# A change to a kernel

A Trainium2 kernel in raw Bass. Each change is traced through the code before it is run; then its result is given, and at the end why.

## The inputs

From the reference program:

~~~python
kernel_name = 'mk_gnn_ffn_d1_gnn_r16_d39c63'
~~~

The reference program's inputs, by name, type and shape:

~~~text
x: float32 [6250, 256]
src: int32 [100000]
dst: int32 [100000]
L0_gnn_W: float32 [256, 256]
L0_gnn_att_src: float32 [8, 32]
L0_gnn_att_dst: float32 [8, 32]
L0_gnn_bias: float32 [256]
L0_gnn_W_res: float32 [256, 256]
L0_gnn_ln1_g: float32 [256]
L0_gnn_ln1_b: float32 [256]
L0_gnn_ln2_g: float32 [256]
L0_gnn_ln2_b: float32 [256]
L0_gnn_ffn_w1: float32 [256, 1024]
L0_gnn_ffn_b1: float32 [1024]
L0_gnn_ffn_w2: float32 [1024, 256]
L0_gnn_ffn_b2: float32 [256]
L0_ffn_Wr: float32 [256, 8]
L0_ffn_br: float32 [8]
L0_ffn_ln_g: float32 [8, 256]
L0_ffn_ln_b: float32 [8, 256]
L0_ffn_W1: float32 [8, 256, 1024]
L0_ffn_b1: float32 [8, 1024]
L0_ffn_W2: float32 [8, 1024, 256]
L0_ffn_b2: float32 [8, 256]
~~~

## The kernel

This version passes the check below. Parts that the changes do not touch are left out, as marked.

~~~python
from contextlib import ExitStack
import concourse.bass as bass
from concourse import mybir
F32 = mybir.dt.float32
I32 = mybir.dt.int32
BF16 = mybir.dt.bfloat16
U32 = mybir.dt.uint32
F32R = mybir.dt.float32r
ALU = mybir.AluOpType
ACT = mybir.ActivationFunctionType
AX = mybir.AxisListType
P = 128
BIG = 1.0e30
EPS = 1e-5
SLOPE = 0.2
def build(nc, x, src, dst, gW, att_src, att_dst, g_bias, gW_res, ln1_g, ln1_b, ln2_g, ln2_b,
          f_w1, f_b1, f_w2, f_b2, Wr, br, ln_g, ln_b, W1, b1, W2, b2, out):
    N, D = x.shape
    HEADS, HD = att_src.shape
    HID = f_w1.shape[1]
    E = Wr.shape[1]
    KC = D // P
    MC = HID // P
    NT = -(-N // P)
    NB = -(-NT // 4)
    EB = 256
    NEB = dst.shape[0] // EB
    WIN = NT + 1
    GS = 8
    NG = -(-(NEB + NT - 1) // GS)
    NSTEP = NG * GS
    NK = -(-NSTEP // P)
    GT = 2 * GS
    HC = HD + 1
    AGG = HEADS * HC
    ROW = AGG + HEADS
    WROW = ROW + HEADS
# ... lines 38 to 40 left out
    CAP = -(-N // SLOT) * SLOT + SLOT
# ... lines 42 to 46 left out
    with ctx:
        pe, dve, act, pool, sp = nc.tensor, nc.vector, nc.scalar, nc.gpsimd, nc.sync
        def sem(name):
            return ctx.enter_context(nc.semaphore(name))
# ... lines 51 to 71 left out
        PIECE = 512
        NPIECE = 2 * WSZ // PIECE
        split_w = dram("split_w", [E + 1, 2, 2, P, WSZ])
        bank = [ctx.enter_context(nc.psum_tensor(f"bank{i}", [P, 512], F32)) for i in range(8)]
        def keep(name, shape, dt=F32):
            return ctx.enter_context(nc.sbuf_tensor(name, shape, dt))
# ... lines 78 to 81 left out
        ones = keep("ones", [P, P])
# ... lines 83 to 94 left out
        win_mem = keep("win_mem", [P, WIN * WROW])
        win = cut(win_mem, 0, WIN, WROW)
        early = ExitStack()
        def sb1(name, shape, dt=F32):
            return early.enter_context(nc.sbuf_tensor(name, shape, dt))
        OH0 = NGB * GT * ROW
        OT0 = OH0 + 2 * GT * P
        edge_mem = sb1("edge_mem", [P, OT0 + 2 * GT * P])
        def part(offset, *shape):
            return cut(edge_mem, offset, *shape)
        def half_part(offset):
            return part(offset, GT * P // 2).bitcast(BF16).rearrange("p (t n) -> p t n", n=P)
        gath = [part(i * GT * ROW, GT, ROW) for i in range(NGB)]
        onehot = [part(OH0 + i * GT * P, GT, P) for i in range(2)]
        onehot16 = [half_part(OT0 + i * GT * P // 2) for i in range(2)]
        onehot_t = [half_part(OT0 + (2 + i) * GT * P // 2) for i in range(2)]
        o = 2 * GT * ROW
        xs = [part(o + i * 4 * D, 4, D) for i in range(3)]
        o += 12 * D
        xnT = [part(o + i * KC * 512, KC, 512) for i in range(2)]
        o += 2 * KC * 512
        Wc = part(o, KC, D + 2 * HEADS)
        o += KC * (D + 2 * HEADS)
        att = part(o, 2, D)
        att_tmp = part(o + 2 * D, D)
        assert o + 3 * D <= OH0 and KC * P == D
        src_col = sb1("src_col", [P, NK * P, 2], I32)
        dst_col = sb1("dst_col", [P, NK * P, 2])
        last_col = sb1("last_col", [P, NK * P, 2])
# ... lines 124 to 129 stand in the diff
        Wres = sb1("Wres", [P, KC, D])
        bias_row = sb1("bias_row", [1, D])
        xn_in, res_out = [[sb1(f"{n}{i}", [P, D]) for i in range(2)] for n in ("xn_in", "res_out")]
        PB0 = OH0
        first = part(PB0, NEB).bitcast(I32)
        first_w = part(PB0 + 400, NEB)
        iota_b = part(PB0 + 800, 400).bitcast(I32)
        le = part(PB0 + 1200, NEB)
        rows_i = part(PB0 + 1600, NK, EB).bitcast(I32)
        rows_s = part(PB0 + 1600 + NK * EB, NK, EB)
        rows_d = part(PB0 + 1600 + 2 * NK * EB, NK, EB + 2)
# ... lines 141 to 146 stand in the diff
        kcol = sb1("kcol", [P, NK], I32)
        iota_col = sb1("iota_col", [P, 1])
        tk_i = sb1("tk_i", [P, NK], I32)
        iota_i = part(OT0 + 2 * GT * P - P, P).bitcast(I32)
        seg_new = [sb1(f"seg_new{i}", [HEADS * GS, EB]) for i in range(2)]
        seg_last = [sb1(f"seg_last{i}", [HEADS * GS, EB]) for i in range(2)]
        seg_max = sb1("seg_max", [HEADS * GS, EB])
        asrc = sb1("asrc", [P, 2, GS, HEADS])
        cand = sb1("cand", [P, 2, GS, 3, HEADS + 1], BF16)
# ... lines 156 to 161 stand in the diff
        max_sum = sb1("max_sum", [P, GS, HEADS + 1])
        rest = sb1("rest", [P, GS, 2 * HEADS])
        shift0 = sb1("shift0", [P, GS, HEADS])
        absent = sb1("absent", [P, GS])
        exponent = sb1("exponent", [P, GT + GS, HEADS])
        score, scale_arg = exponent[:, 0:GT, :], exponent[:, GT:GT + GS, :]
        piece_full = [sb1(f"piece_full{i}", [P, PIECE]) for i in range(2)]
        piece_hi, piece_lo = ([sb1(f"piece_{n}{i}", [P, PIECE], F32R) for i in range(2)] for n in ("hi", "lo"))
# ... lines 170 to 185 left out
        def sb2(name, shape, dt=F32):
            return middle.enter_context(nc.sbuf_tensor(name, shape, dt))
        BUF = GT * ROW
# ... lines 189 to 227 left out
        def sb3(name, shape, dt=F32):
            return late.enter_context(nc.sbuf_tensor(name, shape, dt))
# ... lines 230 to 253 left out
        pool_const, dve_const, dve_step, act_step, pool_step = (
            sem(n) for n in ("pool_const", "dve_const", "dve_step", "act_step", "pool_step"))
# ... lines 256 to 259 left out
        x_turned, xnT_ready = sem("x_turned"), sem("xnT_ready")
        h_made, h_kept, table_written = sem("h_made"), sem("h_kept"), sem("table_written")
        turned_stored = [sem(f"turned_stored{i}") for i in range(2)]
        res_consts, res_made, res_kept = sem("res_consts"), sem("res_made"), sem("res_kept")
        xn_loaded, residual_written = [[sem(f"{n}{i}") for i in range(2)] for n in ("xn_loaded", "residual_written")]
# ... lines 265 to 270 stand in the diff
        seg_loaded = [sem(f"seg_loaded{i}") for i in range(2)]
        oh_ready, oht_ready, oh_wide = sem("oh_ready"), sem("oht_ready"), sem("oh_wide")
        oht_step = sem("oht_step")
        places_loaded = [sem(f"places_loaded{i}") for i in range(2)]
        asrc_ready, asrc_turned = sem("asrc_ready"), sem("asrc_turned")
# ... lines 276 to 279 left out
        scale_taken, parts_ready = sem("scale_taken"), sem("parts_ready")
# ... lines 281 to 286 left out
        def nodes_sp():
# ... lines 288 to 290 left out
            for s, vec in enumerate((att_src, att_dst)):
                sp.dma_start(att[:, s, :], vec.rearrange("h d -> (h d)").unsqueeze(0).to_broadcast([P, D])).then_inc(const_loaded, 16)
# ... lines 293 to 312 left out
        def store_table(b):
            n = tiles_of(b)
            sp.wait_ge(h_kept, 4 * b + n)
            sp.wait_ge(win_set, 2)
            sp.dma_start(node_table[rows_of(b), :].rearrange("(t p) c -> p t c", p=P),
                         win[:, 4 * b:4 * b + n, 0:ROW]).then_inc(table_written, 16)
# ... lines 319 to 321 left out
        def load_x(b):
# ... lines 323 to 329 left out
            if n > 1:
                sp.dma_start(buf[:, 0:n - 1, :], x[4 * b * P:(NT - 1) * P, :].rearrange("(t p) d -> p t d", p=P)).then_inc(x_loaded[b % 3], 16)
            sp.dma_start(buf[0:last_rows, n - 1, :], x[(NT - 1) * P:N, :]).then_inc(x_loaded[b % 3], 16)
# ... lines 333 to 335 left out
        def step(ins):
            ins.then_inc(dve_step, 1)
            dve_steps[0] += 1
            return dve_steps[0]
# ... lines 340 to 355 left out
        def nodes_dve():
# ... lines 357 to 361 left out
            dve.memset(win[:, :, 0:AGG].rearrange("p w (h c) -> p w h c", c=HC)[:, :, :, HD:HC], 1.0).then_inc(win_set, 1)
            dve.wait_ge(win_set, 1)
            dve.memset(win[:, NT, :], 0.0).then_inc(win_set, 1)
# ... lines 365 to 393 left out
        def node_stats(b):
# ... lines 395 to 403 left out
            dve.tensor_scalar(mv[:, 0:n, 1], mv[:, 0:n, 1], 1.0 + EPS, EPS * EPS, ALU.mult, ALU.add).then_inc(stats_ready, 1)
# ... lines 405 to 411 left out
        def nodes_pool():
            pool.memset(ident[:, :], 0.0).then_inc(pool_const, 1)
            pool.memset(ones[:, :], 1.0).then_inc(pool_const, 1)
# ... lines 415 to 419 left out
            pool.iota(fill_id[:, :], pattern=[[1, 2]], base=NT * P, channel_multiplier=2).then_inc(pool_const, 1)
# ... lines 421 to 431 left out
        def nodes_pe():
            pe.wait_ge(pool_const, 7)
            for i in range(NB + 2):
# ... lines 435 to 444 left out
                if i >= 2:
# ... lines 446 to 448 left out
                    for j in range(tiles_of(b)):
                        w = 4 * b + j
                        if w >= 3:
                            pe.wait_ge(h_kept, w - 2)
# ... lines 453 to 456 left out
        def nodes_act():
            for i in range(NB + 2):
# ... lines 459 to 469 left out
                if i >= 2:
                    b = i - 2
                    act.wait_ge(win_set, 2)
                    for j in range(tiles_of(b)):
# ... lines 474 to 477 left out
                        act.copy(win[:, w, AGG:WROW], bank[2 + w % 3][:, D:D + 2 * HEADS]).then_inc(h_kept, 1)
        dst_rows = dst.rearrange("(b e) -> b e", e=EB)
        src_rows = src.rearrange("(b e) -> b e", e=EB)
        COLS = (7, 8, 10)
# ... lines 482 to 496 left out
        def prep_pool(i):
# ... lines 498 to 500 left out
            if i in GATHER_AT:
                pool.wait_ge(steps_located, 1)
                half = -(-NK // 2)
                for c in (range(half), range(half, NK))[GATHER_AT.index(i)]:
                    at = bass.IndirectOffsetOnAxis(ap=tk_i[:, c:c + 1], axis=0)
                    pool.indirect_dma_start(rows_i[:, c, :], None, dst_rows, at).then_inc(rows_gathered, 16)
                    pool.indirect_dma_start(rows_s[:, c, :].bitcast(I32), None, src_rows, at).then_inc(rows_gathered, 16)
        def prep_pe(i):
            if i == 0:
                pe.wait_ge(firsts_ready, 1)
                pe.wait_ge(pool_const, 7)
                pe.matmul(bank[7][:, 0:NEB], ones[0:1, :], first_w[0:1, :], start=True, stop=True).then_inc(firsts_spread, 1)
            if i == 4:
                pe.wait_ge(steps_located, 2)
# ... lines 515 to 520 stand in the diff
                else:
                    pe.wait_ge(src_as_float, 1)
                at = COLS.index(i)
                for j in range(2):
                    if at >= 1:
                        pe.wait_ge(cols_copied, 2 * (at - 1) + j + 1)
                    for c in range(NK):
                        source = (src_f[:, c, j * P:(j + 1) * P], rows_d[:, c, 1 + j * P:1 + (j + 1) * P],
                                  rows_n[:, c, j * P:(j + 1) * P])[at]
                        ins = pe.transpose(bank[5 + j][:, c * P:(c + 1) * P], source, ident[:, :])
                    ins.then_inc(cols_turned, 1)
        def prep_dve(i):
            if i == 0:
# ... lines 534 to 537 left out
                t = step(dve.tensor_scalar(first_w[0:1, :], first[0:1, :], float(NT - 1), None, ALU.min))
# ... lines 539 to 541 left out
                dve.tensor_tensor(first_w[0:1, :], first_w[0:1, :], iota_b[0:1, 0:NEB], ALU.add).then_inc(firsts_ready, 1)
            if i in COUNT_AT:
# ... lines 544 to 549 left out
                for c in (range(half), range(half, NK))[COUNT_AT.index(i)]:
                    t = step(dve.tensor_scalar(le, bank[7][:, 0:NEB], kf[:, c:c + 1], None, ALU.is_le))
                    dve.wait_ge(dve_step, t)
                    t = step(dve.tensor_reduce(tf[:, c:c + 1], le, AX.X, ALU.add))
                    dve.wait_ge(dve_step, t)
            if i == COUNT_AT[1]:
                t = step(dve.tensor_scalar(tf, tf, -1.0, None, ALU.add))
                dve.wait_ge(dve_step, t)
                dve.tensor_copy(tk_i[:, :], tf).then_inc(steps_located, 1)
                t = step(dve.tensor_tensor(wf, kf, tf, ALU.subtract))
                dve.wait_ge(dve_step, t)
                dve.tensor_scalar(kf, wf, float(P), None, ALU.mult).then_inc(steps_located, 1)
                dve.wait_ge(steps_located, 2)
# ... lines 563 to 570 stand in the diff
                for k in range(1, GS):
                    t = step(dve.tensor_single_scalar(win_delta[:, :, k], win_delta[:, :, k], 3 + 3 * k, ALU.logical_shift_left))
# ... lines 573 to 578 stand in the diff
                dve.wait_ge(dve_step, t)
                for c in range(NK):
                    t = step(dve.tensor_scalar(rows_d[:, c, 1:EB + 1], rows_i[:, c, :], kf[:, c:c + 1], None, ALU.subtract))
                dve.wait_ge(dve_step, t)
                dve.tensor_copy(src_f, rows_s.bitcast(I32)).then_inc(src_as_float, 1)
                dve.tensor_copy(rows_p, rows_d[:, :, 1:EB + 1]).then_inc(places_made, 1)
                for c in range(NK):
                    t = step(dve.tensor_tensor(rows_n[:, c, :], rows_d[:, c, 1:EB + 1], rows_d[:, c, 0:EB], ALU.not_equal))
                dve.wait_ge(dve_step, t)
                dve.tensor_scalar(rows_n, rows_n, -BIG, None, ALU.mult).then_inc(new_ready, 1)
            if i in COLS:
                target = (src_col, dst_col, last_col)[COLS.index(i)]
                for j in range(2):
                    dve.wait_ge(cols_turned, 2 * COLS.index(i) + j + 1)
                    dve.tensor_copy(target[:, :, j], bank[5 + j][:, 0:NK * P]).then_inc(cols_copied, 1)
            if i == 9:
                dve.wait_ge(steps_stored, 16)
                for c in range(NK):
                    ins = dve.tensor_tensor(rows_n[:, c, :], rows_d[:, c, 1:EB + 1], rows_d[:, c, 2:EB + 2], ALU.not_equal)
                ins.then_inc(last_ready, 1)
        b_asrc, b_cand = bank[0], bank[0]
        EW, MW = 3 * 2 * HEADS, 3 * (HEADS + 1)
        E_CUT = 512 // EW
        edge_banks = ((bank[1], 0, 0, E_CUT), (bank[7], 0, E_CUT, GT))
        MS0 = (GT - E_CUT) * EW
        assert MS0 + GS * MW <= 512
# ... lines 605 to 628 left out
        def load_piece(i):
            e, which, q = piece_at(i)
            columns = (HID, D)[which]
            whole, part = (1, columns // PIECE) if columns >= PIECE else (PIECE // columns, 1)
            at, width = q // part * whole, min(columns, PIECE)
            if i >= 2:
                sp.wait_ge(piece_low, i - 1)
            sp.dma_start(piece_full[i % 2][:, :].rearrange("p (k c) -> p k c", k=whole),
                         W_pieces[which][e][:, at:at + whole, q % part * width:(q % part + 1) * width]).then_inc(piece_loaded[i % 2], 16)
# ... lines 638 to 647 left out
        def high_piece(i):
# ... lines 649 to 652 left out
            act.copy(piece_hi[i % 2][:, :], piece_full[i % 2][:, :]).then_inc(piece_high, 1)
# ... lines 654 to 677 left out
        def edges_sp():
            sp.dma_start(br_b[:, :], br.unsqueeze(0).to_broadcast([P, E])).then_inc(small_loaded, 16)
# ... lines 680 to 691 left out
            sp.dma_start(bias_row[:, :], g_bias.unsqueeze(0)).then_inc(res_consts, 16)
# ... lines 693 to 699 left out
            for g in range(NG):
# ... lines 701 to 707 left out
                sp.dma_start(seg_new[g % 2][:, :], step_new[r, :].unsqueeze(1).to_broadcast([GS, HEADS, EB])).then_inc(seg_loaded[g % 2], 16)
                sp.dma_start(seg_last[g % 2][:, :], step_last[r, :].unsqueeze(1).to_broadcast([GS, HEADS, EB])).then_inc(seg_loaded[g % 2], 16)
                if g >= 2:
                    sp.wait_ge(edge_vals, g - 1)
                sp.dma_start(onehot_t[g % 2].rearrange("p t n -> p (t n)"),
                             step_place[r, :].rearrange("k e -> (k e)").unsqueeze(0).to_broadcast([P, GS * EB])).then_inc(places_loaded[g % 2], 16)
                next_residual(g - 2)
            next_residual(NG - 2)
            next_residual(NG - 1)
# ... lines 717 to 723 left out
        def next_residual(w):
            if 0 <= w < NT:
                store_residual(w)
                if w + 2 < NT:
                    load_xn(w + 2)
        def residual_product(w):
# ... lines 730 to 736 left out
            pe.matmul(b_res, ones[0:1, :], bias_row[0:1, :], start=False, stop=True).then_inc(res_made, 1)
        def keep_residual(w):
            act.wait_ge(res_made, w + 1)
            if w >= 2:
# ... lines 741 to 746 stand in the diff
            act.wait_ge(place_rows_stored, 16)
            for g in range(-1, NG + 1):
                n = g + 1
                if n < NG:
# ... lines 751 to 754 left out
                    act.copy(asrc[:, :, :, :], gb[:, :, :, AGG:ROW].rearrange("p k j h -> p j k h")).then_inc(asrc_ready, 1)
# ... lines 756 to 764 left out
                    act.activation(o16, o16, ACT.Relu, scale=-1.0, bias=ones[:, 0:1]).then_inc(oh_ready, 1)
                    oht = onehot_t[n % 2].rearrange("p t n -> p (t n)")
                    act.wait_ge(places_loaded[n % 2], 16 * (n // 2 + 1))
                    act.activation(oht, oht, ACT.Abs, scale=-1.0, bias=iota_col[:, 0:1]).then_inc(oht_step, 1)
                    for i in pieces_of(n):
# ... lines 770 to 775 stand in the diff
                    values = b_cand[:, EB:EB + P].rearrange("p (j k h) -> p j k h", j=2, k=GS)
                    if n >= 1:
                        act.wait_ge(maxima_made, n)
                    act.copy(cand[:, :, :, 0, HEADS:HEADS + 1],
                             last_col[:, n * GS:(n + 1) * GS, :].rearrange("p k j -> p j k").unsqueeze(3))
                    act.wait_ge(cand_turned, n + 1)
                    act.copy(cand[:, :, :, 0, 0:HEADS], values).then_inc(cand_high, 1)
                if 0 <= g < NG:
                    act.wait_ge(scale_taken, g + 1)
# ... lines 785 to 789 left out
                if n < NG:
                    act.wait_ge(cand_left, n + 1)
                    act.copy(cand[:, :, :, 1, 0:HEADS], cand_rest[:, :, :, :]).then_inc(cand_middle, 1)
                if 0 <= g < NG:
                    act.wait_ge(oh_ready, g + 1)
# ... lines 795 to 800 stand in the diff
            pe.wait_ge(h_kept, NT)
            pe.wait_ge(xnT_ready, KC * NB)
            pe.wait_ge(dve_const, 3)
            for g in range(-1, NG + 1):
                n = g + 1
                if g >= 1:
                    for k in range(GS):
                        sum_step(g - 1, k)
                        if k == 1 and g - 1 < NT:
                            residual_product(g - 1)
                if n < NG:
# ... lines 812 to 817 left out
                if 0 <= g < NG:
# ... lines 819 to 844 left out
        def sum_step(g, k):
            at = g * GS + k
            pe.wait_ge(weighted, NM * g + piece_of(2 * k + 1) + 1)
            pe.wait_ge(oh_wide, g + 1)
            if at >= 3:
                pe.wait_ge(added, at - 2)
            for j in range(2):
                ins = pe.matmul(bank[4 + at % 3][:, 0:AGG], onehot[g % 2][:, 2 * k + j, :], gath[g % NGB][:, 2 * k + j, 0:AGG],
                                start=(j == 0), stop=(j == 1))
            ins.then_inc(summed, 1)
        def edges_dve():
            words = {}
            def window(g, k):
                if g not in words:
                    words[g] = dve.value_load(win_word[0:1, g:g + 1], min_val=0, max_val=(1 << 27) - 1)
                w = words[g] & 63
                if k:
                    w = w + ((words[g] >> (3 + 3 * k)) & 7)
                return nc.s_assert_within(w, 0, WIN - 1, skip_runtime_bounds_check_because="a step's window is at most WIN - 1")
            def node_chain(g):
                ms = max_sum[:, :, :]
                window(g, 0)
                dve.wait_ge(maxima_made, g + 1)
                dve.tensor_reduce(ms, b_ms.rearrange("p (k i c) -> p k c i", i=3, c=HEADS + 1), AX.X, ALU.add).then_inc(maxima_read, 1)
# ... lines 869 to 894 stand in the diff
                t = step(dve.scalar_tensor_tensor(shift0[:, :, :], old[:, :, 0:HEADS], SLOPE, old[:, :, 0:HEADS], ALU.mult, ALU.max))
                yield
                dve.wait_ge(dve_step, t)
                t = step(dve.tensor_copy(parts[:, :, 0, :], nodeval[:, :, :]))
                if g >= 1:
                    dve.wait_ge(weights_ready, g)
                dve.tensor_tensor(scale_arg, shift0[:, :, :], nodeval[:, :, HEADS:2 * HEADS], ALU.subtract).then_inc(scale_taken, 1)
                yield
                dve.wait_ge(dve_step, t)
                t = step(dve.tensor_tensor(rest[:, :, :], nodeval[:, :, :], parts[:, :, 0, :], ALU.subtract))
                yield
                dve.wait_ge(dve_step, t)
                t = step(dve.tensor_copy(parts[:, :, 1, :], rest[:, :, :]))
                yield
                dve.wait_ge(dve_step, t)
                dve.tensor_tensor(parts[:, :, 2, :], rest[:, :, :], parts[:, :, 1, :], ALU.subtract).then_inc(parts_ready, 1)
            def messages(g, m):
                first_, end = PIECES_M[m]
                r = slice(first_, end)
                rows_ = gath[g % NGB][:, r, 0:AGG].rearrange("p t (h c) -> p t h c", c=HC)
                dve.wait_ge(weights_ready, g + 1)
                dve.tensor_tensor(rows_, rows_, wgt[:, r, :].unsqueeze(3).to_broadcast([P, end - first_, HEADS, HC]), ALU.mult).then_inc(weighted, 1)
            dve.memset(cand[:, :, :, 1:3, HEADS:HEADS + 1], 0.0).then_inc(edge_setup, 1)
            dve.wait_ge(table_written, n_table)
            dve.wait_ge(steps_stored, 32)
            dve.wait_ge(dve_step, dve_steps[0])
            for g in range(-1, NG + 1):
                n = g + 1
                if g >= 0:
                    small = node_chain(g) if g < NG else iter(())
                    next(small, None)
                    for k in range(GS if g >= 1 else 0):
                        p, at = g - 1, (g - 1) * GS + k
# ... lines 928 to 930 left out
                        w = window(p, k)
                        acc = win[:, w, 0:AGG]
                        acc_h = acc.rearrange("p (h c) -> p h c", c=HC)
                        dve.wait_ge(weights_ready, p + 1)
                        if at:
                            dve.wait_ge(added, at)
                        t_scaled = step(dve.tensor_tensor(acc_h, acc_h, scale[:, k, :].unsqueeze(2).to_broadcast([P, HEADS, HC]), ALU.mult))
                        next(small, None)
                        dve.wait_ge(dve_step, t_scaled)
                        dve.wait_ge(summed, at + 1)
                        dve.tensor_tensor(acc, acc, bank[4 + at % 3][:, 0:AGG], ALU.add).then_inc(added, 1)
# ... lines 942 to 944 left out
                if n < NG:
# ... lines 946 to 951 left out
                    dve.tensor_tensor_scan(seg_max[:, :], seg_new[n % 2][:, :], b_asrc[0:HEADS * GS, 0:EB], -BIG, ALU.add, ALU.max).then_inc(scanned, 1)
                    dve.wait_ge(scanned, n + 1)
                    dve.tensor_tensor(seg_max[:, :], seg_max[:, :], seg_last[n % 2][:, :], ALU.mult).then_inc(masked, 1)
# ... lines 955 to 1028 left out
        def layer_sp():
            pieces_stored(sp, N_PIECES)
            sp.wait_ge(summed, GS * (NG - 3))
            for i, to in enumerate((fw1_hi, fw1_lo)):
                sp.dma_start(to.rearrange("p a b -> p (a b)").bitcast(F32), split_w[E, 0, i, :, :]).then_inc(w1_loaded, 16)
            sp.wait_ge(summed, GS * (NG - 2))
            for i, to in enumerate((fw2_hi, fw2_lo)):
                sp.dma_start(to.rearrange("p a b -> p (a b)").bitcast(F32), split_w[E, 1, i, :, :]).then_inc(w2_loaded, 16)
            sp.wait_ge(summed, GS * (NG - 1))
            sp.dma_start(g2_row, ln2_g.unsqueeze(0).to_broadcast([P, D])).then_inc(layer_vectors, 16)
# ... lines 1039 to 1041 left out
            sp.wait_ge(added, GS * NG)
            sp.dma_start(cst, f_b2.unsqueeze(0).to_broadcast([P, D])).then_inc(layer_vectors, 16)
            sp.dma_start(ln2_b_row, ln2_b.unsqueeze(0).to_broadcast([P, D])).then_inc(layer_vectors, 16)
            sp.wait_ge(filling_ready, 1)
            sp.dma_start(out[NT * P:, :].rearrange("(p i) c -> p i c", i=2), filling[:, :, 0:D]).then_inc(filled_sp, 16)
# ... lines 1047 to 1056 left out
        def load_residual(b):
# ... lines 1058 to 1060 left out
            if b == 0:
                sp.wait_ge(residual_written[0], 16 * ((NT + 1) // 2))
                sp.wait_ge(residual_written[1], 16 * (NT // 2))
            sp.dma_start(res_in[i][:, 0:n, :], residual[batch_rows(b), :].rearrange("(t p) d -> p t d", p=P)).then_inc(res_loaded[i], 16)
        def load_rows(b):
# ... lines 1066 to 1072 left out
            if n > 1:
                sp.dma_start(x_in[i][:, 0:n - 1, :], x[tiles_before(b) * P:(NT - 1) * P, :].rearrange("(t p) d -> p t d", p=P)).then_inc(rows_loaded[i], 16)
            sp.dma_start(x_in[i][0:last_rows, n - 1, :], x[(NT - 1) * P:N, :]).then_inc(rows_loaded[i], 16)
        def row_loads(b):
            return 16 * (b // 2 + 1) + (16 if b == NB - 1 and batch_tiles(b) > 1 else 0)
        def layer_act():
            act.wait_ge(small_loaded, 16 * n_small)
            act.wait_ge(added, GS * NG)
# ... lines 1081 to 1124 left out
        def copy_zT(b):
# ... lines 1126 to 1128 left out
            for k in range(KC):
                act.wait_ge(z_turned, KC * b + k + 1)
                act.copy(zT[:, k, 0:n * P], z_bank(b, k)[:, 0:n * P]).then_inc(zT_ready, 1)
# ... lines 1132 to 1155 left out
        def layer_pool_program():
            pool.wait_ge(added, GS * NG)
# ... lines 1158 to 1160 left out
            pool.iota(ids[:, :], pattern=[[P, NT]], base=0, channel_multiplier=1).then_inc(layer_pool, 1)
# ... lines 1162 to 1181 left out
        def dispatch(b):
# ... lines 1183 to 1185 left out
            for j in range(batch_tiles(b)):
                w = tiles_before(b) + j
                r = P if w < NT - 1 else last_rows
                for s_ in range(2):
                    pool.indirect_dma_start(
                        expert_rows, bass.IndirectOffsetOnAxis(ap=pos[0:r, b % 2, j, s_:s_ + 1], axis=0),
                        win[0:r, w, 0:XROW], None).then_inc(dispatched[b % 2], 16)
        def layer_pe():
            pe.wait_ge(small_loaded, 16 * n_small)
            pe.wait_ge(added, GS * NG)
# ... lines 1196 to 1214 left out
        def hid_product(b, m):
            n, at = batch_tiles(b), MC * b + m
# ... lines 1217 to 1263 left out
        def logits(b):
# ... lines 1265 to 1267 left out
            for j in range(batch_tiles(b)):
                for k in range(KC):
                    ins = pe.matmul(bank[6][:, j * E:(j + 1) * E], zT[:, k, j * P:(j + 1) * P], wr_sb[:, k, :],
                                    start=(k == 0), stop=(k == KC - 1))
            ins.then_inc(logits_made, 1)
        def count_places(b):
# ... lines 1274 to 1277 left out
            for j in range(n):
                for i in range(j + 1):
                    pe.matmul(bank[6][:, j * E:(j + 1) * E], (tri16 if i == j else ones16)[:, :], both[:, i, :],
                              start=(i == 0), stop=(i == j))
            for i in range(n):
                ins = pe.matmul(bank[6][:, 4 * E:5 * E], ones16[:, :], both[:, i, :], start=(i == 0), stop=(i == n - 1))
            ins.then_inc(counted, 1)
# ... lines 1285 to 1290 stand in the diff
            def row_stats(b, which, first_, end):
                stats, mv, _ = norm_bufs[which]
                for j in range(first_, end):
                    t = step(dve.bn_stats(stats[:, j, :], rows[b % 4][:, j, :]))
                dve.wait_ge(dve_step, t)
# ... lines 1296 to 1299 left out
            def merge(b):
                n, i, r = batch_tiles(b), b % 2, rows[b % 4]
                wv = win[:, tiles_before(b):tiles_before(b) + n, 0:AGG].rearrange("p t (h c) -> p t h c", c=HC)
                rv = r[:, 0:n, :].rearrange("p t (h d) -> p t h d", d=HD)
                v(dve.reciprocal(rec[:, 0:n, :].unsqueeze(3), wv[:, :, :, HD:HC]))
# ... lines 1305 to 1307 left out
                v(dve.tensor_tensor(rv, wv[:, :, :, 0:HD], rec[:, 0:n, :].unsqueeze(3).to_broadcast([P, n, HEADS, HD]), ALU.mult))
                yield
                dve.wait_ge(res_loaded[i], 16 * (b // 2 + 1))
                dve.tensor_tensor(r[:, 0:n, :], r[:, 0:n, :], res_in[i][:, 0:n, :], ALU.add).then_inc(res_used, 1)
                dve.wait_ge(res_used, b + 1)
                yield
# ... lines 1314 to 1316 left out
                dve.tensor_scalar(var, var, EPS, None, ALU.add).then_inc(m_stats, 1)
                yield
            def merge_scale(b):
# ... lines 1320 to 1322 left out
                dve.scalar_tensor_tensor(m_nm[:, 0:n], mv[:, 0:n, 0], -1.0, rstd[:, 0:n], ALU.mult, ALU.mult).then_inc(m_scaled, 1)
            def z_statistics(b, i):
# ... lines 1325 to 1329 left out
                dve.tensor_scalar(z_arg[:, 0, first_:end], var, EPS, None, ALU.add).then_inc(z_stats, 1)
                dve.tensor_scalar(z_arg[:, 1, first_:end], var, 1.0 + EPS, EPS * EPS, ALU.mult, ALU.add).then_inc(z_stats, 1)
            def z_scale(b, i):
# ... lines 1333 to 1335 left out
                dve.scalar_tensor_tensor(z_nm[:, :, first_:end], mu.unsqueeze(1).to_broadcast([P, 2, end - first_]), -1.0, z_rs[:, :, first_:end],
                                         ALU.mult, ALU.mult).then_inc(z_scaled, 1)
            def base(b):
# ... lines 1339 to 1345 left out
                dve.tensor_tensor(r, r, x_in[i][:, 0:n, :], ALU.add).then_inc(base_ready, 1)
# ... lines 1347 to 1353 left out
            def add_ff(b, j):
# ... lines 1355 to 1359 left out
                dve.tensor_tensor(r, r, bank[4 + j % 2][:, 0:D], ALU.add).then_inc(x1_ready, 1)
            def gates_shift(b):
# ... lines 1362 to 1364 left out
                dve.tensor_tensor(p, bank[6][:, 0:n * E].rearrange("p (t e) -> p t e", e=E),
                                  br_b[:, :].unsqueeze(1).to_broadcast([P, n, E]), ALU.add).then_inc(logits_read, 1)
                dve.wait_ge(logits_read, b + 1)
                v(dve.tensor_reduce(tok[:, 0, 0:n], p, AX.X, ALU.max))
                dve.tensor_tensor(p, p, tok[:, 0, 0:n].unsqueeze(2).to_broadcast([P, n, E]), ALU.subtract).then_inc(probs_shifted, 1)
# ... lines 1370 to 1382 left out
            def gates_rows(b):
# ... lines 1384 to 1392 left out
                dve.tensor_tensor(both[:, 0:n, :], s2[:, :, 0, :], s2[:, :, 1, :], ALU.add).then_inc(both_ready, 1)
# ... lines 1394 to 1398 left out
                dve.tensor_copy(win[:, w0:w0 + n, D:D + 1].bitcast(I32), ids[:, w0:w0 + n].unsqueeze(2)).then_inc(gated, 1)
                dve.wait_ge(gated, b + 1)
            def places(b):
# ... lines 1402 to 1406 left out
                dve.tensor_tensor(filled[:, :], filled[:, :], bank[6][:, 4 * E:5 * E], ALU.add).then_inc(places_read, 1)
# ... lines 1408 to 1414 left out
            def setup():
                dve.wait_ge(layer_pool, 5)
                dve.tensor_copy(tri16[:, :], tri[:, :]).then_inc(layer_dve, 1)
                dve.tensor_copy(ones16[:, :], ones[:, :]).then_inc(layer_dve, 1)
                dve.tensor_scalar(filled[:, :], iota_row[:, 0:E], float(CAP), None, ALU.mult).then_inc(layer_dve, 1)
# ... lines 1420 to 1482 left out
        def layer_ended(eng):
# ... lines 1484 to 1489 left out
            eng.wait_ge(ff_made, NT)
# ... lines 1491 to 1499 left out
        def experts_sp():
            sp.wait_ge(slots_ready, 1)
            for e in range(1, E, 2):
                at = sp.value_load(fill_at[0:1, e:e + 1], min_val=0, max_val=E * CAP)
                sp.dma_start(expert_rows[bass.ds(at, SLOT), :].rearrange("(p i) c -> p i c", i=2), filling[:, :, :]).then_inc(filled_sp, 16)
# ... lines 1505 to 1535 left out
            for j in range(NS + 3):
# ... lines 1537 to 1546 left out
                if j == 0:
                    sp.dma_start(b2_b, b2.rearrange("e d -> (e d)").unsqueeze(0).to_broadcast([P, E * D]).rearrange("p (e d) -> p e d", d=D)).then_inc(b2_loaded, 16)
# ... lines 1549 to 1553 left out
        def experts_dve():
# ... lines 1555 to 1582 left out
            dve.tensor_tensor(slot_i[:, 2, 2:NS], se[:, 2:NS], se[:, 0:NS - 2], ALU.not_equal).then_inc(slots_ready, 1)
# ... lines 1584 to 1586 left out
            def take(j):
# ... lines 1588 to 1598 left out
                dve.tensor_copy(slot_gate[:, j % NTB, :].unsqueeze(2), xmeta[j % 3][:, :, bass.ds(e + 1, 1)]).then_inc(tok_taken, 1)
# ... lines 1600 to 1611 left out
            def result(j):
                if j == 0:
                    dve.wait_ge(b2_loaded, 16)
                for t in range(2):
# ... lines 1616 to 1619 left out
                    dve.tensor_tensor(y, bank[5 + t][:, 0:D], b2_b[:, expert[j], :], ALU.add).then_inc(y_read, 1)
                    dve.wait_ge(y_read, 2 * j + t + 1)
                    dve.tensor_scalar(y, y, slot_gate[:, j % NTB, t:t + 1], None, ALU.mult).then_inc(y_ready, 1)
# ... lines 1623 to 1635 left out
        def experts_act():
            act.wait_ge(slots_ready, 1)
            for e in range(0, E, 2):
                at = act.value_load(fill_at[0:1, e:e + 1], min_val=0, max_val=E * CAP)
                act.dma_start(expert_rows[bass.ds(at, SLOT), :].rearrange("(p i) c -> p i c", i=2), filling[:, :, :]).then_inc(filled_act, 16)
# ... lines 1641 to 1654 left out
            for j in range(NS + 2):
                jt, jf = j - 1, j - 2
                for m in range(MC):
                    if 0 <= jf < NS:
                        at = (MC // 2) * jf + m // 2
                        act.wait_ge(ehid_made, MC * jf + m + 1)
                        if at >= 2 and m % 2 == 0:
                            act.wait_ge(ehid_low_done, at - 1)
# ... lines 1663 to 1669 left out
        def experts_pool():
            layer_ended(pool)
            for js in range(NS):
# ... lines 1673 to 1675 left out
                for t in range(2):
                    pool.indirect_dma_start(
                        out, bass.IndirectOffsetOnAxis(ap=slot_tok[:, js % NTB, t:t + 1], axis=0), yout[js % 3][:, t, :], None,
                        compute_op=ALU.add).then_inc(slot_added, 16)
        def experts_pe():
            layer_ended(pe)
            for j in range(NS + 3):
                jf, js = j - 2, j - 3
                if 0 <= jf < NS:
# ... lines 1685 to 1687 left out
                    for m in range(MC):
                        at = MC * jf + m
                        if at >= 4:
                            pe.wait_ge(gelu_done, at - 3)
# ... lines 1692 to 1758 left out
~~~

## The check

Each version is built for the chip and then run in the instruction-level simulator with its race detector on. The run must end, and the outputs must be finite and agree with the reference within bounds. A version can fail by a data race, a semaphore race, a deadlock, NaN or inf, wrong values, a read of memory that it has not written, or a refusal by the build. The simulator fills memory that was never written with NaN and refuses most reads of bytes that still belong to an earlier tile.

## Change 1, to the kernel above

~~~diff
--- before.py
+++ after.py
@@ -124,6 +124,7 @@
         win_row = sb1("win_row", [1, NSTEP], I32)
         win_delta = sb1("win_delta", [1, NG, GS], I32)
         win_word = sb1("win_word", [1, NG], I32)
+        reset = sb1("reset", [P, NG, GS])
         g1 = sb1("g1", [P, 2, KC])
         node_sum = [[sb1(f"node_{name}{i}", shape) for name, shape in (("stats", [P, 4, 6]), ("mv", [P, 4, 2]), ("root", [P, 4]))]
                     for i in range(2)]
@@ -141,6 +142,9 @@
         rows_n = part(PB0 + 1600 + 3 * NK * EB + 16, NK, EB)
         rows_p = part(PB0 + 1600 + 4 * NK * EB + 16, NK * EB // 2).bitcast(BF16).rearrange("p (c e) -> p c e", e=EB)
         assert PB0 + 1600 + 4 * NK * EB + 16 + NK * EB // 2 <= OT0 + 2 * GT * P - P
+        win_f = part(PB0, 800)[0:1, 0:NSTEP]
+        reset_row = part(PB0 + 800, 800)[0:1, 0:NSTEP]
+        assert NSTEP <= 800
         src_f = rows_i[:, :, :].bitcast(F32)
         count = sb1("count", [P, 4 * 5])
         kf, tf, wf = count[:, 0:NK], count[:, NK:2 * NK], count[:, 2 * NK:3 * NK]
@@ -156,6 +160,8 @@
         cand_rest = sb1("cand_rest", [P, 2, GS, HEADS])
         old = sb1("old", [P, GS, 2 * HEADS])
         newm = sb1("newm", [P, GS, HEADS])
+        found, running = sb1("found", [P, HEADS, GS]), sb1("running", [P, HEADS, GS])
+        topm, reset_wide = sb1("topm", [P, GS, HEADS]), sb1("reset_wide", [P, HEADS, GS])
         nodeval = sb1("nodeval", [P, GS, 2 * HEADS])
         parts = sb1("parts", [P, GS, 3, 2 * HEADS], BF16)
         edge_sum = sb1("edge_sum", [P, GT, 2 * HEADS])
@@ -265,6 +271,8 @@
         prep_loaded, steps_located, win_spread = sem("prep_loaded"), sem("steps_located"), sem("win_spread")
         firsts_ready, firsts_spread = sem("firsts_ready"), sem("firsts_spread")
         rows_gathered, new_ready, last_ready = sem("rows_gathered"), sem("new_ready"), sem("last_ready")
+        resets_made, resets_spread, resets_kept = sem("resets_made"), sem("resets_spread"), sem("resets_kept")
+        old_read, tops_made, tops_kept = sem("old_read"), sem("tops_made"), sem("tops_kept")
         steps_stored, places_made, place_rows_stored = sem("steps_stored"), sem("places_made"), sem("place_rows_stored")
         cols_turned, cols_copied, src_as_float = sem("cols_turned"), sem("cols_copied"), sem("src_as_float")
         gathered = [sem(f"gathered{i}") for i in range(NGB)]
@@ -515,6 +523,9 @@
                 for c in range(NK):
                     ins = pe.matmul(bank[7][0:1, c * P:(c + 1) * P], wf[:, c:c + 1], ident[:, :], start=True, stop=True)
                 ins.then_inc(win_spread, 1)
+            if i == 11:
+                pe.wait_ge(resets_made, 1)
+                pe.matmul(bank[7][:, 0:NSTEP], ones[0:1, :], reset_row[0:1, :], start=True, stop=True).then_inc(resets_spread, 1)
             if i in COLS:
                 if i == COLS[2]:
                     pe.wait_ge(last_ready, 1)
@@ -563,8 +574,14 @@
             if i == 9:
                 wr = win_row[:, :].rearrange("o (g k) -> o g k", k=GS)
                 dve.wait_ge(win_spread, 1)
+                step(dve.tensor_copy(win_f[:, :], bank[7][0:1, 0:NSTEP]))
                 t = step(dve.tensor_copy(win_row[:, :], bank[7][0:1, 0:NSTEP]))
                 dve.wait_ge(dve_step, t)
+                t = step(dve.tensor_tensor(reset_row[:, 1:NSTEP], win_f[:, 1:NSTEP], win_f[:, 0:NSTEP - 1], ALU.not_equal))
+                dve.wait_ge(dve_step, t)
+                t = step(dve.tensor_scalar(reset_row[:, 1:NSTEP], reset_row[:, 1:NSTEP], -BIG, None, ALU.mult))
+                dve.wait_ge(dve_step, t)
+                dve.memset(reset_row[:, :].rearrange("o (g k) -> o g k", k=GS)[:, :, 0], -BIG).then_inc(resets_made, 1)
                 t = step(dve.tensor_tensor(win_delta[:, :, 1:GS], wr[:, :, 1:GS], wr[:, :, 0:1].to_broadcast([1, NG, GS - 1]), ALU.subtract))
                 t = step(dve.tensor_copy(win_word[:, :], wr[:, :, 0]))
                 dve.wait_ge(dve_step, t)
@@ -573,6 +590,9 @@
                     dve.wait_ge(dve_step, t)
                     t = step(dve.tensor_tensor(win_word[:, :], win_word[:, :], win_delta[:, :, k], ALU.bitwise_or))
                     dve.wait_ge(dve_step, t)
+            if i == 12:
+                dve.wait_ge(resets_spread, 1)
+                dve.tensor_copy(reset[:, :, :].rearrange("p g k -> p (g k)"), bank[7][:, 0:NSTEP]).then_inc(resets_kept, 1)
             if i == 6:
                 dve.wait_ge(rows_gathered, 16 * 2 * NK)
                 t = step(dve.memset(rows_d[:, :, :], -1.0e6))
@@ -741,6 +761,29 @@
                 act.wait_ge(residual_written[w % 2], 16 * (w // 2))
             act.copy(res_out[w % 2][:, :], b_res).then_inc(res_kept, 1)
         def edges_act():
+            words = {}
+            def window(g, k):
+                if g not in words:
+                    words[g] = act.value_load(win_word[0:1, g:g + 1], min_val=0, max_val=(1 << 27) - 1)
+                w = words[g] & 63
+                if k:
+                    w = w + ((words[g] >> (3 + 3 * k)) & 7)
+                return nc.s_assert_within(w, 0, WIN - 1, skip_runtime_bounds_check_because="a step's window is at most WIN - 1")
+            def read_old(g):
+                if g >= 1:
+                    act.wait_ge(scale_taken, g)
+                    act.wait_ge(tops_kept, g)
+                act.copy(reset_wide[:, :, :], reset[:, g, :].unsqueeze(1).to_broadcast([P, HEADS, GS]))
+                for k in range(GS):
+                    ins = act.copy(old[:, k, :], win[:, window(g, k), AGG:WROW])
+                ins.then_inc(old_read, 1)
+            def keep_tops(g):
+                act.wait_ge(tops_made, g + 1)
+                for k in range(GS):
+                    ins = act.copy(win[:, window(g, k), AGG:ROW], topm[:, k, :])
+                ins.then_inc(tops_kept, 1)
+            act.wait_ge(h_kept, NT)
+            act.wait_ge(resets_kept, 1)
             act.wait_ge(cols_copied, 2 * 3)
             act.wait_ge(new_ready, 1)
             act.wait_ge(steps_stored, 32)
@@ -770,6 +813,8 @@
                         high_piece(i)
                     act.wait_ge(oht_step, n + 1)
                     act.activation(oht, oht, ACT.Relu, scale=-1.0, bias=ones[:, 0:1]).then_inc(oht_ready, 1)
+                if 0 <= g < NG - 1:
+                    keep_tops(g)
                 if 0 <= g - 1 < NT:
                     keep_residual(g - 1)
                 if n < NG:
@@ -795,6 +840,8 @@
                     if g >= 2:
                         act.wait_ge(summed, GS * (g - 2) + GS)
                     act.copy(onehot[g % 2], onehot16[g % 2]).then_inc(oh_wide, 1)
+                if n < NG:
+                    read_old(n)
         def edges_pe():
             pe.wait_ge(edge_setup, 1)
             pe.wait_ge(cols_copied, 2 * 3)
@@ -869,26 +916,33 @@
                 dve.wait_ge(maxima_read, g + 1)
                 t = step(dve.tensor_scalar(absent[:, :], ms[:, :, HEADS], BIG, -BIG, ALU.mult, ALU.add))
                 dve.wait_ge(dve_step, t)
-                t = step(dve.tensor_tensor(newm[:, :, :], ms[:, :, 0:HEADS], absent[:, :].unsqueeze(2).to_broadcast([P, GS, HEADS]), ALU.add))
-                dve.wait_ge(dve_step, t)
-                for k in range(GS):
-                    w = window(g, k)
-                    if k:
-                        dve.wait_ge(dve_step, t)
-                    t = step(dve.tensor_copy(old[:, k, :], win[:, w, AGG:WROW]))
-                    yield
-                    dve.wait_ge(dve_step, t)
-                    t = step(dve.tensor_tensor(win[:, w, AGG:ROW], win[:, w, AGG:ROW], newm[:, k, :], ALU.max))
-                    yield
+                t = step(dve.tensor_tensor(found[:, :, :].rearrange("p h k -> p k h"), ms[:, :, 0:HEADS],
+                                           absent[:, :].unsqueeze(2).to_broadcast([P, GS, HEADS]), ALU.add))
+                yield
+                dve.wait_ge(dve_step, t)
+                dve.wait_ge(old_read, g + 1)
+                t = step(dve.tensor_tensor_scan(running[:, :, :].rearrange("p h k -> p (h k)"), reset_wide[:, :, :].rearrange("p h k -> p (h k)"),
+                                                found[:, :, :].rearrange("p h k -> p (h k)"), -BIG, ALU.add, ALU.max))
+                yield
+                dve.wait_ge(dve_step, t)
+                run_k = running[:, :, :].rearrange("p h k -> p k h")
+                t = step(dve.tensor_tensor(newm[:, 1:GS, :], run_k[:, 0:GS - 1, :],
+                                           reset[:, g, 1:GS].unsqueeze(2).to_broadcast([P, GS - 1, HEADS]), ALU.add))
+                yield
+                dve.tensor_tensor(topm[:, :, :], run_k, old[:, :, 0:HEADS], ALU.max).then_inc(tops_made, 1)
+                yield
+                dve.wait_ge(dve_step, t)
+                dve.wait_ge(tops_made, g + 1)
+                t = step(dve.tensor_tensor(old[:, 1:GS, 0:HEADS], old[:, 1:GS, 0:HEADS], newm[:, 1:GS, :], ALU.max))
+                yield
                 dve.wait_ge(dve_step, t)
                 if g >= 1:
                     dve.wait_ge(edge_vals, g)
-                step(dve.tensor_tensor(newm[:, :, :], newm[:, :, :], old[:, :, 0:HEADS], ALU.max))
                 t = step(dve.tensor_copy(nodeval[:, :, 0:HEADS], old[:, :, HEADS:2 * HEADS]))
                 yield
                 dve.wait_ge(dve_step, t)
-                for m in (newm[:, :, :], old[:, :, 0:HEADS]):
-                    t = step(dve.tensor_tensor(m, m, nodeval[:, :, 0:HEADS], ALU.add))
+                step(dve.tensor_tensor(newm[:, :, :], topm[:, :, :], nodeval[:, :, 0:HEADS], ALU.add))
+                t = step(dve.tensor_tensor(old[:, :, 0:HEADS], old[:, :, 0:HEADS], nodeval[:, :, 0:HEADS], ALU.add))
                 yield
                 dve.wait_ge(dve_step, t)
                 step(dve.scalar_tensor_tensor(nodeval[:, :, HEADS:2 * HEADS], newm[:, :, :], SLOPE, newm[:, :, :], ALU.mult, ALU.max))
@@ -1285,6 +1339,7 @@
         def layer_dve_program():
             dve.wait_ge(small_loaded, 16 * n_small)
             dve.wait_ge(added, GS * NG)
+            dve.wait_ge(tops_kept, NG - 1)
             pieces_stored(dve, N_PIECES)
             def v(ins):
                 dve.wait_ge(dve_step, step(ins))
~~~

### Trace

1. Hunks in order.
   - `reset` [P, NG, GS] in SBUF.
   - `win_f` and `reset_row`, views of `edge_mem` at PB0 and PB0+800.
   - `found`, `running`, `topm`, `reset_wide`.
   - Six semaphores: `resets_made`, `resets_spread`, `resets_kept`, `old_read`, `tops_made`, `tops_kept`.
   - `prep_pe(11)`: a matmul into `bank[7]`.
   - `prep_dve(9)` builds `reset_row`; `prep_dve(12)` copies bank 7 to `reset`.
   - ACT gains `window`, `read_old`, `keep_tops`, and two waits at its start.
   - `keep_tops(g)` and `read_old(n)` enter the ACT loop.
   - `node_chain` replaces the eight-step max loop by one scan.
   - `layer_dve_program` waits `tops_kept` NG-1.

2. Scratch aliasing. `win_f` lies over `first` and `first_w`; `reset_row` lies over `iota_b` and `le`. DVE reads `first` at i=0, PE reads `first_w` before `firsts_spread`, and each `le` reduction is followed by `dve.wait_ge(dve_step, t)`. The new writes come at i=9, after `win_spread`, which depends on `steps_located` 2 and so on all of those. `rows_i` starts at PB0+1600, while `reset_row` ends at PB0+800+NSTEP, at most 1600. No overlap with live data.

3. Building the reset row. The two copies from bank 7 are steps t-1 and t, and the wait on t covers both. `not_equal`, the multiply and the memset each follow a wait. Element 0 is not written by the first two, but the memset at k=0 of every group writes it, so PE reads no unwritten byte. `resets_made` is on the memset.

4. Bank 7. DVE's reads at i=9 finish before `resets_made`, and PE's write at i=11 waits for it. The width fits: NK*P columns already fit one bank, and NSTEP is at most NK*P. DVE reads after `resets_spread`. The next writers are the edge matmuls: `edges_pe` waits `edge_setup`, which DVE issues after step 12, and ACT holds its edge work behind `resets_kept`. Ordered.

5. Are i=11 and i=12 reached? The largest printed index of the passing code is 10, and the lines that drive the prep calls are left out. If the calls stopped at 10, ACT would hang on `resets_kept`. The printed lines do not decide this; it remains a modest risk.

6. First trip of the edge loop. ACT at g=-1 ends with `read_old(0)`, with no waits of its own; `h_kept` NT, `resets_kept` 1 and the earlier `win_set` 2 cover `win` and `reset`. `win_word` was finished by DVE before step 12, so `value_load` sees it. `old_read` becomes 1. DVE at g=0 waits `old_read` 1, scans, and raises `tops_made` to 1. ACT at g=0 meets it in `keep_tops(0)`, giving `tops_kept` 1, and `read_old(1)` waits `scale_taken` 1 and `tops_kept` 1. Both are reachable.

7. Middle trip, g=5: can ACT and DVE block each other? `keep_tops(5)` waits `tops_made` 6, from DVE trip 5. On the way DVE needs `weights_ready` 5 and `old_read` 6, both made by ACT in trip 4, and `summed` from PE, which needs `oh_wide` 5, also from ACT trip 4. PE's `asrc_ready` for n=6 precedes `keep_tops(5)` on ACT. No printed cycle. Last trips: `keep_tops` runs for g=0..NG-2, so `tops_kept` ends at NG-1. `read_old(NG-1)` and the layer both ask for exactly that.

8. Buffer reuse. `topm(g)` is written after `old_read` g+1, which follows ACT's wait on `tops_kept` g, so ACT's reads are done. `reset_wide` and `old` are rewritten after `scale_taken` g; DVE has then passed its waits on the scan and on `shift0`, the last reader of `old`. The in-place max on `old` waits `tops_made` g+1, so the `topm` read of `old` is done. DVE's own read of `reset` is ordered through ACT: `resets_kept`, then `old_read`.

9. Arithmetic. The old loop gave old[k] = the window's maximum before step k, and newm[k] = its maximum including step k. The scan computes max(state + reset, found) per head, with reset -BIG at k=0 and at a window change. For windows 3,3,4 in one group, running[1] covers steps 0 and 1, while running[2] drops to found[2]. `newm[k]` = running[k-1] + reset[k] is neutral at the change. `topm` = max(running, old) equals the former newm. Sums reach about -2e30, finite in fp32. Windows are step minus block, so equal windows stand together while they ascend. `keep_tops` writes in ascending k, and the last write of a window holds the greatest value. The last group's tops are not kept, and no later group reads them.

10. `keep_tops` with windows 3,3: two ACT copies write the same bytes of `win` with no wait between. Is that a race? DVE waits before overlapping writes, as between the two `win_set` memsets. The Trainium skill gives ScalarE a strict FIFO queue and warns about same-engine read-after-write; here nothing reads between the two writes. The final value follows issue order, and `tops_kept` sits on the last copy. Whether the detector reports such a pair is not shown, so this stays open as a possible fault.

11. ACT writes `win` columns AGG:ROW while DVE may update 0:AGG of the same window: disjoint bytes. The table store's read of AGG:ROW is over before DVE raises `tops_made`, through `table_written`. Later users of `win` wait `added` GS*NG, which follows `old_read` NG and therefore `tops_kept` NG-1.

12. Legality. The scan takes [P, HEADS*GS] views; ACT copies with broadcast input and run-time window match forms already in use on DVE. SBUF grows by one small array of at most 512 words and four tiny ones; no full total can be formed.

13. Weighing: values, reuse and semaphore counts close. The riskiest access is `keep_tops`' repeated write of one window, held by ACT's in-order queue and by `tops_kept` on the last copy. Behind it stand the unseen prep range and the detector's treatment of that pair. The forecast is a pass, with a data race as the chief alternative.

Verdict before the run: it passes the check (chance of passing: 66 in 100).

### Result

The version failed with a data race.

~~~text
RaceCondition: Single-core race (core 0)
WRITE(win_mem) without proper synchronization with prior op WRITE(win_mem) which is Activation instruction #179, but this WRITE is only synchronized with Activation instructions through #176.
Prior Instruction I-11191 : ACT TensorCopy wait:S[tops_made]>=1 out=[dt.float32@win_mem_set:R[Activation_tmp_11056][[14000, 128], [1, 8]]] in=[dt.float32@topm_set:[[64, 128], [1, 8]]] 
Current Instruction I-11192 : ACT TensorCopy out=[dt.float32@win_mem_set:R[Activation_tmp_11071][[14000, 128], [1, 8]]] in=[dt.float32@topm_set+8:[[64, 128], [1, 8]]] 
~~~

## Trying a fix

Step 10 found it: I-11191 and I-11192 are `keep_tops(0)` at k=0 and k=1 on `win_mem`. The second write must follow Activation #179 but is synchronized only through #176. Each copy therefore needs a completion count that the next copy awaits; FIFO order is insufficient.

~~~diff
--- before.py
+++ after.py
@@ -773,5 +773,5 @@
                 if g >= 1:
                     act.wait_ge(scale_taken, g)
-                    act.wait_ge(tops_kept, g)
+                    act.wait_ge(tops_kept, GS * g)
                 act.copy(reset_wide[:, :, :], reset[:, g, :].unsqueeze(1).to_broadcast([P, HEADS, GS]))
                 for k in range(GS):
@@ -781,6 +781,7 @@
                 act.wait_ge(tops_made, g + 1)
                 for k in range(GS):
-                    ins = act.copy(win[:, window(g, k), AGG:ROW], topm[:, k, :])
-                ins.then_inc(tops_kept, 1)
+                    if k:
+                        act.wait_ge(tops_kept, GS * g + k)
+                    act.copy(win[:, window(g, k), AGG:ROW], topm[:, k, :]).then_inc(tops_kept, 1)
             act.wait_ge(h_kept, NT)
             act.wait_ge(resets_kept, 1)
@@ -1340,5 +1341,5 @@
             dve.wait_ge(small_loaded, 16 * n_small)
             dve.wait_ge(added, GS * NG)
-            dve.wait_ge(tops_kept, NG - 1)
+            dve.wait_ge(tops_kept, GS * (NG - 1))
             pieces_stored(dve, N_PIECES)
             def v(ins):
~~~

Within a group, each write now waits for all earlier ones, and `read_old` waits for `GS * g` before the next group. The NG-1 calls end at `GS * (NG - 1)`, exactly the layer's count, so the new waits can be met. No SBUF or semaphore is added. The main remaining risk is a later race or wrong value hidden by this early stop, especially around `win` or left-out layer code; a pass remains likely. Chance of passing: 83 in 100.

The patched version passed the check.

The run confirms the added waits and the counts `GS * g` and `GS * (NG - 1)` together; none was tested alone, and the patched version was not run on a chip. The patch cures the fault and keeps the change. It gives up overlap between ACT's eight copies, even where their windows differ. The stores could instead go back to DVE in `node_chain`, with waits on `dve_step` between them; that was not tried.

## Why change 1 failed

The message reports two ACT writes to `win_mem` with no synchronization between them. It gives both addresses as registers; step 9 shows that the two windows can be equal. The rule for this check, on ACT and on DVE: a write over bytes that an earlier write of the same engine names needs a wait or an explicit drain that covers that write's completion.

In the passing kernel, `if k: dve.wait_ge(dve_step, t)` and the wait before the max stood between such writes. The change removed them with the block.

For a chip the matter is unclear: the Trainium skill calls ScalarE's queue strict FIFO, and queue order alone does not show that the earlier write is complete when the later one starts.

The trace in hindsight. Step 10 found the exact pair, argued that nothing reads between the writes and that "The final value follows issue order", and left open only whether the detector reports such a pair. Step 13 called it "held by ACT's in-order queue". Both let issue order stand for completion of the earlier write.

Step 9 leaned on the same assumption: "the last write of a window holds the greatest value" needs the writes to land in order.

The printed code spoke against it. Step 10 itself cited the wait between the two `win_set` memsets, yet no step listed the removed `if k: dve.wait_ge(dve_step, t)` as lost. ACT also orders its own overlapping work, as with `act.wait_ge(oht_step, n + 1)` between the two activations on `oht`.

Step 5's doubt about the prep range was answered by the first run: ACT passed `resets_kept` and reached `keep_tops(0)`. The patched version ran to its end with right values, which bears out steps 7 and 9 for that version: no deadlock, and the scan's arithmetic holds.

To carry over. When a loop of register-addressed writes moves to another engine, list the per-iteration waits that the removed loop had, and ask whether two iterations can name the same bytes; if they can, this checker needs a wait or an explicit drain between the writes even when all are on ACT or all on DVE.
